# A change to a kernel

A Trainium2 kernel in raw Bass. Each change is traced through the code before it is run; then its result is given, and at the end why.

## The inputs

From the reference program:

~~~python
kernel_name = 'mk_gnn_resnorm_d2_gnn_r16_fe69d6'
_drawn_inputs = setup_inputs
def setup_inputs(seed: int=0):
    np.random.seed(seed)
    _w = jnp.asarray
    def _rec_inputs():
        import jax
        import jax.numpy as jnp
        _gk = jax.random.key(seed)
        x = -0.0004402 + 1 * jax.random.normal(jax.random.fold_in(_gk, 1), (6250, 16), jnp.float32)
        src = jax.random.randint(jax.random.fold_in(_gk, 2), (200000,), 0, 6250, jnp.int32)
        dst = jax.random.randint(jax.random.fold_in(_gk, 3), (200000,), 0, 6250, jnp.int32)
        _o = jnp.argsort(dst, stable=True)
        src = src[_o]
        dst = dst[_o]
        edge_attr_16 = -3.57403e-05 + 0.999761 * jax.random.normal(jax.random.fold_in(_gk, 12), (200000, 16), jnp.float32)
        return (x, src, dst, edge_attr_16)
    x, src, dst, edge_attr_16 = _rec_inputs()
    def _L0_gnn_setup():
        import jax, jax.numpy as jnp
        import numpy as np
        N_NODES = 1875
        N_EDGES = 18750
        IN_FEATS = 16
        OUT_FEATS = 16
        EDGE_DIM = 16
        key = jax.random.key(seed)
        ks = jax.random.split(key, 8)
        feat = jax.random.normal(ks[0], (N_NODES, IN_FEATS), dtype=jnp.float32)
        efeat = jax.random.normal(ks[1], (N_EDGES, EDGE_DIM), dtype=jnp.float32)
        W_msg = jax.random.normal(ks[2], (EDGE_DIM, IN_FEATS * OUT_FEATS), dtype=jnp.float32) * 0.1
        b_msg = jnp.zeros((IN_FEATS * OUT_FEATS,), dtype=jnp.float32)
        W_attn = jax.random.normal(ks[3], (EDGE_DIM, IN_FEATS * OUT_FEATS), dtype=jnp.float32) * 0.1
        b_attn = jnp.zeros((IN_FEATS * OUT_FEATS,), dtype=jnp.float32)
        src = jax.random.randint(ks[4], (N_EDGES,), 0, N_NODES, dtype=jnp.int32)
        dst = jax.random.randint(ks[5], (N_EDGES,), 0, N_NODES, dtype=jnp.int32)
        return {'feat': feat, 'efeat': efeat, 'W_msg': W_msg, 'b_msg': b_msg, 'W_attn': W_attn, 'b_attn': b_attn, 'src': src, 'dst': dst}
    _L0_gnn_all = _L0_gnn_setup()
    _L0_gnn_in = {k: v for k, v in _L0_gnn_all.items() if k in ('W_msg', 'b_msg', 'W_attn', 'b_attn')}
    del _L0_gnn_all
    def _L1_gnn_setup():
        import jax, jax.numpy as jnp
        import numpy as np
        N_NODES = 6250
        N_EDGES = 200000
        D_FEAT = 16
        key = jax.random.key(seed)
        k1, k2, k3 = jax.random.split(key, 3)
        x = jax.random.normal(k1, (N_NODES, D_FEAT), dtype=jnp.float32)
        edge_index = jax.random.randint(k2, (2, N_EDGES), 0, N_NODES, dtype=jnp.int64)
        edge_attr = jax.random.normal(k3, (N_EDGES, D_FEAT), dtype=jnp.float32)
        return {'x': x, 'edge_index': edge_index, 'edge_attr': edge_attr}
    _L1_gnn_all = _L1_gnn_setup()
    _L1_gnn_in = {k: v for k, v in _L1_gnn_all.items() if k in ()}
    del _L1_gnn_all
    return {'x': x, 'src': src, 'dst': dst, 'edge_attr_16': edge_attr_16, 'L0_gnn_W_msg': _L0_gnn_in['W_msg'], 'L0_gnn_b_msg': _L0_gnn_in['b_msg'], 'L0_gnn_W_attn': _L0_gnn_in['W_attn'], 'L0_gnn_b_attn': _L0_gnn_in['b_attn']}
def setup_inputs(seed=0):
    import zlib
    import numpy as np
    out = dict(_drawn_inputs(seed))
    spreads = {'L0_gnn_b_msg': (0.0, 0.1), 'L0_gnn_b_attn': (0.0, 0.1)}
    factors = {}
    for name, (base, spread) in spreads.items():
        noise = np.random.default_rng([zlib.crc32(name.encode()), seed]).standard_normal(out[name].shape)
        drawn = base * np.exp(spread * noise) if base else spread * noise
        out[name] = jnp.asarray(drawn.astype(out[name].dtype))
    for name, factor in factors.items():
        out[name] = (out[name] * factor).astype(out[name].dtype)
    return out
~~~

## The kernel

This version passes the check below. Parts that the changes do not touch are left out, as marked.

~~~python
import concourse.bass as bass
from concourse import mybir
from contextlib import ExitStack
N = 6250
E = 200000
L = 8
NC = 49
NP = 128 * NC
EB = 512
# ... lines 10 to 21 stand in the diff
K = 100
# ... lines 23 to 28 stand in the diff
    RECD = nc.dram_tensor("rec_d", [EP, RW], i32, kind="Internal").ap()
    RTD = nc.dram_tensor("rt_d", [NR, 4], f32, kind="Internal").ap()
    NIDD = nc.dram_tensor("nid_d", [NR + 2], f32, kind="Internal").ap()
    E0D = nc.dram_tensor("e0_d", [NR], f32, kind="Internal").ap()
# ... lines 33 to 38 stand in the diff
        def sb(name, shape, dt=f32):
            return ctx.enter_context(nc.sbuf_tensor(name, shape, dt))
        def sem(name):
            return ctx.enter_context(nc.semaphore(name))
# ... lines 43 to 46 left out
        IDB = sb("IDB", [128, 128], bf16)
# ... lines 48 to 54 left out
        EM = sb("EM", [128, 3, L * 512])
# ... lines 56 to 68 left out
        GI = sb("GI", [128, NC], i32)
        G1 = sb("G1", [128, NC])
        G2 = sb("G2", [128, NC])
        G3 = sb("G3", [128, NC])
# ... lines 73 to 78 stand in the diff
        F5 = EM[:, 2, 2880:3840].rearrange("p (w c) -> p w c", w=4)
# ... lines 80 to 90 left out
        TC = sb("TC", [120, 2, 128])
# ... lines 92 to 95 left out
        E0 = sb("E0", [128, RC], i32)
# ... lines 97 to 120 stand in the diff
        MF = sb("MF", [128, 256])
# ... lines 122 to 127 left out
        EV = sb("EV", [128, 3, L * 16])
        GC = 7
# ... lines 130 to 137 left out
        RSH = sb("RSH", [128, 2, RC + 1])
# ... lines 139 to 146 stand in the diff
        ST = sb("ST", [128, 4, NC])
        RCN2 = sb("RCN2", [128, NC])
        PW = ctx.enter_context(nc.psum_tensor("PW", [128, 4, 512], f32))
        PTB = ctx.enter_context(nc.psum_tensor("PTB", [128, L * 128], bf16))
# ... lines 151 to 171 stand in the diff
            rows_of_all = eng.alloc_register(f"rows_{eng.engine.value}")
            eng.wait_ge(S["v_pc"], 1)
# ... lines 174 to 184 left out
        def _(sp):
            sp.dma_start(CS[:, :], cst).then_inc(S["d_cs"], 16)
# ... lines 187 to 204 stand in the diff
            for k, part in enumerate((0, 0, 0, 1, 1, 2)):
                sp.dma_start(WS[16 * k:16 * k + 16, :], WH[0:16, part, :]).then_inc(S["d_w2"], 16)
            for k in range(3):
# ... lines 208 to 223 stand in the diff
                sp.dma_start(DTD[128 * u:128 * u + 128, :], DNS[:, u % 4, :]).then_inc(d_st[u % 4], 16)
            def masks(t, nt):
                if t < nt:
                    if t >= 3:
# ... lines 228 to 233 stand in the diff
                        for k in range(2):
                            sp.dma_start(FLD[k, 120 * h:120 * h + 120].unsqueeze(1), FLT[:, h, k:k + 1])\
                              .then_inc(S["d_fl"], 16)
                if t == 6:
                    sp.wait_ge(S["d_fl"], 64)
                    for h in range(2):
                        for k in range(2):
                            sp.dma_start(FLG2[:, k, h, :], FLD[k:k + 1, :].broadcast_to([128, RC])).then_inc(S["d_fg"], 16)
                if t == 8:
                    sp.dma_start(tiles[:, NS:RC, :], DI[:, :].unsqueeze(1).broadcast_to([128, RC - NS, DW])).then_inc(S["d_ini"], 16)
# ... lines 244 to 247 left out
            def stored(nt):
                for u in range(nt - 3, nt):
                    store(u)
                for b in range(4):
                    sp.wait_ge(d_st[b], 16 * len(range(b, nt, 4)))
# ... lines 253 to 257 left out
            sp.wait_ge(S["a_fx"], 1)
            sp.dma_start(DTD[NR:NR + RC, :].rearrange("(h t) w -> t h w", h=2), FXS[:, :, :]).then_inc(S["d_fx"], 16)
            sp.wait_ge(S["v_fin"], 1)
            sp.dma_start(out[0:127 * NC, :].rearrange("(p c) k -> p c k", c=NC), Y2[0:127, :, :]).then_inc(S["d_out"], 16)
            sp.dma_start(out[127 * NC:N, :].unsqueeze(0), Y2[127:128, 0:N - 127 * NC, :]).then_inc(S["d_out"], 16)
            sp.wait_ge(S["d_out"], 32)
        @block.gpsimd
        def _(g):
            g.memset(FLW[:, :], 0.0).then_inc(S["g_m"], 1)
            g.wait_ge(S["g_m"], 1)
            flv = FLW[:, :].rearrange("p (i a o) -> p i a o", a=2, o=16)
            g.memset(M1[:, :], -1.0).then_inc(S["g_m"], 1)
            g.memset(DI[:, :], 0.0).then_inc(S["g_m"], 1)
            g.wait_ge(S["g_m"], 3)
# ... lines 272 to 296 stand in the diff
            g.dma_start(NIDD[1:NR + 1].rearrange("(p c) -> p c", c=RC), RN[:, :]).then_inc(S["d_s1"], 16)
            g.dma_start(NIDD[0:1].unsqueeze(0), SENT[:, 0:1]).then_inc(S["d_s1"], 16)
            g.dma_start(NIDD[NR + 1:NR + 2].unsqueeze(0), SENT[:, 1:2]).then_inc(S["d_s1"], 16)
# ... lines 300 to 302 left out
            g.dma_start(TN[:, :, 0:128], v0).then_inc(S["d_tl"], 16)
# ... lines 304 to 349 stand in the diff
            g.wait_ge(S["v_gi"], 1)
            g.wait_ge(S["d_fx"], 16)
            g.wait_ge(S["d_ini"], 32)
            for c in range(NC):
                q = c // GC
                if c % GC == 0 and q >= 2:
                    g.wait_ge(S["v_e"], 5 * (q - 2) + 5)
                    g.wait_ge(S["a_r"], 2 * (q - 2) + 2)
                g.indirect_dma_start(DTT[:, q % 2, c % GC, :], None, DTD,
                                     bass.IndirectOffsetOnAxis(ap=GI[:, c:c + 1], axis=0)).then_inc(d_dt[q % 2], 16)
        @block.scalar
        def _(a):
            a.wait_ge(S["d_w"], 16)
# ... lines 363 to 399 stand in the diff
                 .then_inc(S["a_u"], 1)
# ... lines 401 to 414 stand in the diff
                    evac(t + 1)
                    product(t + 1)
                if t < nt:
                    a.wait_ge(S["v_scan"], 2 * t + 2)
                    a.activation(MC[:, t, :].rearrange("p (h k) -> p h k", k=2),
                                 MT[:, t % 2, :].rearrange("p (h r) -> p h r", r=128)[:, :, 0:128:127], ACT.Copy)\
                     .then_inc(S["a_mc"], 1)
                    e = EM[:, t % 3, :].rearrange("p (x a o) -> p x a o", a=2, o=16)
                    a.wait_ge(S["v_sub"], t + 1)
# ... lines 424 to 431 stand in the diff
                    u = t - 1
                    a.wait_ge(S["p_sum"], u + 1)
# ... lines 434 to 442 stand in the diff
            for k in range(4):
                a.wait_ge(S["v_ex"], k + 1)
                a.activation(SCR[8 + k], SCR[4 + k], ACT.Exp).then_inc(S["a_ex"], 1)
            a.wait_ge(S["p_fx"], 1)
            a.activation(FXS[:, :, :], PW[0:120, :, :].rearrange("p (h b) w -> p h (b w)", h=2)[:, :, 0:DW], ACT.Copy)\
             .then_inc(S["a_fx"], 1)
            for g in range(NG):
                a.wait_ge(d_dt[g % 2], 16 * GC * (g // 2 + 1))
                d = DTT[:, g % 2, :, 0:512].rearrange("p c (a i o) -> p c a i o", a=2, o=16)
                if g >= 1:
                    a.wait_ge(S["a_r"], 2 * g)
                a.activation(LN.rearrange("p (c i o) -> p c i o", i=16, o=16), d[:, :, 0, :, :], ACT.Ln)\
                 .then_inc(S["a_r"], 1)
                a.wait_ge(S["a_r"], 2 * g + 1)
                if g >= 1:
                    a.wait_ge(S["v_e"], 5 * (g - 1) + 3)
                a.activation(RR, LN, ACT.Exp, scale=-1.0).then_inc(S["a_r"], 1)
            for k in range(2):
                a.wait_ge(S["v_var"], k + 1)
                a.activation(ST[:, 2, :], ST[:, 1, :], ACT.Sqrt).then_inc(S["a_z"], 1)
        @block.tensor
        def _(pe):
            pe.wait_ge(S["d_cs"], 16)
            pe.wait_ge(S["v_p"], 1)
            pe.matmul(PMB[:, 0:NB], ONE, FF[:, :], start=True, stop=True).then_inc(S["p_f"], 1)
            pe.wait_ge(S["v_p"], 3)
            pe.matmul(PMB[:, 0:1], TRI, INC[:, NC - 1:NC], start=True, stop=True)
            pe.wait_ge(S["g_m"], 11)
            pe.matmul(PMB[0:1, 1:2], INC[:, NC - 1:NC], DI[:, 0:1], start=True, stop=True).then_inc(S["p_o"], 1)
            pe.wait_ge(S["v_p"], 4)
            pe.transpose(PMB[0:4, 0:128], F4[:, :, RC - 1], IDN).then_inc(S["p_x"], 1)
            pe.wait_ge(S["v_p"], 5)
            pe.transpose(PMB[:, 0:4], CX[:, 0:128], CS[0:4, 0:4]).then_inc(S["p_y"], 1)
            pe.wait_ge(S["d_tl"], 64)
            for h in range(2):
                for k, a in enumerate((TN[:, :, 1:129], TE, TC)):
                    b = (PMB, PDN)[h]
                    pe.transpose(b[:, 128 * k:128 * k + 120], a[:, h, :], CS[0:120, 0:120]).then_inc(S["p_t"], 1)
# ... lines 481 to 498 stand in the diff
                    i = pe.matmul(PW[:, j % 4, :], LT[:, t % 2, 128 * j:128 * j + 128], WS[:, :], start=True, stop=True)
                i.then_inc(S["p_W"], 1)
# ... lines 501 to 509 stand in the diff
                    if j == 4:
                        pe.wait_ge(S["v_gm"], 2 * t + 2)
                    em = EM[:, t % 3, 512 * j:512 * j + 512].rearrange("p (i a o) -> p a i o", a=2, o=16)
                    i = pe.matmul(PDN[:, 0:512], U[:, t % 3, :], em, start=(j == 0), stop=(j == L - 1))
                    if j == L - 1:
                        i.then_inc(S["p_sum"], 1)
            def products(t, nt):
# ... lines 517 to 526 left out
                    pe.transpose(PMB[:, 128:256], MX[:, 128:256], IDN).then_inc(S["p_mT"], 1)
# ... lines 528 to 539 stand in the diff
            T(0)
# ... lines 541 to 559 left out
        def _(v):
# ... lines 561 to 567 left out
            v.tensor_copy(IDB[:, :], IDN).then_inc(S["v_id"], 1)
            v.wait_ge(S["d_f"], 16)
            v.tensor_copy(FF[:, :], FI[:, :]).then_inc(S["v_p"], 1)
            v.wait_ge(S["a_w"], 1)
# ... lines 572 to 597 stand in the diff
                for c in range(5 * g5, 5 * g5 + 5):
                    link(v.tensor_scalar(JK[:, 0:NB], FB[:, :], NVAL[:, c:c + 1], None, ALU.is_lt, ALU.add,
                                         accum_out=BC[:, c:c + 1]))
# ... lines 601 to 615 stand in the diff
            link(v.tensor_copy(TI[:, :], T1[:, :]))
            link(v.tensor_scalar(TJ[:, :], TI[:, :], 3, None, ALU.logical_shift_right))
            link(v.tensor_copy(NRW[:, :], TJ[:, :]))
            v.wait_ge(S["g_m"], 11)
            i = v.tensor_tensor_scan(INC[:, :], NRW[:, :], ZR[:, 0:NC], 0.0, ALU.add, ALU.add)
            i.then_inc(S["v_p"], 2)
            v.wait_ge(S["v_p"], 3)
# ... lines 623 to 626 left out
            link(v.tensor_scalar(NV[:, :, 3], T1[:, :], OFF[:, 0:1], None, ALU.add))
            link(v.tensor_copy(NV[:, :, 0], NVAL[:, 0:NC]))
            link(v.tensor_copy(NV[:, :, 1], SS[:, 0:49]))
# ... lines 630 to 636 stand in the diff
# ... lines 637 to 649 left out
            v.tensor_copy(GI[:, :], G1[:, :]).then_inc(S["v_gi"], 1)
# ... lines 651 to 654 left out
            v.tensor_copy(CY[:, :], F4[:, :, RC - 1]).then_inc(S["v_p"], 1)
            v.wait_ge(S["p_x"], 1)
            link(v.tensor_copy(CT[:, :], PMB[0:4, 0:128]))
            v.tensor_tensor_scan(CX[:, 1:129], CT[:, :], CT[:, :], -1.0, ALU.max, ALU.max).then_inc(S["v_p"], 1)
# ... lines 659 to 664 left out
            link(v.tensor_tensor(R1[:, :], F5[:, 2, :], R2[:, :], ALU.subtract))
            v.tensor_scalar(RCN[:, :], R1[:, :], float(L), 0.0, ALU.min, ALU.max).then_inc(S["v_rr"], 1)
            v.wait_ge(S["v_rr"], 1)
# ... lines 668 to 674 stand in the diff
            v.tensor_tensor(mk[:, :, 1, :], TN[:, :, 1:129], TN[:, :, 0:128], ALU.not_equal).then_inc(S["v_tr"], 1)
            v.tensor_tensor(mk[:, :, 3, :], TN[:, :, 1:129], TN[:, :, 2:130], ALU.not_equal).then_inc(S["v_tr"], 1)
            v.wait_ge(S["v_tr"], 3)
            v.tensor_scalar(mk[:, :, 1, :], mk[:, :, 1, :], BIG, None, ALU.mult).then_inc(S["v_tr"], 1)
            v.tensor_scalar(mk[:, :, 3, :], mk[:, :, 3, :], BIG, None, ALU.mult).then_inc(S["v_tr"], 1)
            v.wait_ge(S["v_tr"], 5)
            v.memset(mk[:, :, 1, 0:1], BIG).then_inc(S["v_tr"], 1)
            v.memset(mk[:, :, 3, 127:128], BIG).then_inc(S["v_tr"], 1)
            v.wait_ge(S["v_tr"], 7)
            v.tensor_copy(mk[:, :, 2, :], mk[:, :, 1, :]).then_inc(S["v_tr"], 1)
            v.tensor_copy(mk[:, :, 4, :], mk[:, :, 3, :]).then_inc(S["v_tr"], 1)
# ... lines 686 to 691 stand in the diff
                b = (PMB, PDN)[h]
                for k, a in enumerate((NID, E0, CNT)):
                    v.tensor_copy(a[:, 120 * h:120 * h + 120], b[:, 128 * k:128 * k + 120]).then_inc(S["v_tr"], 1)
# ... lines 695 to 718 stand in the diff
                    v.tensor_tensor(m4, ea[:, 0:64, :], ea[:, 64:128, :], ALU.max).then_inc(S["v_tree"], 1)
# ... lines 720 to 725 left out
                def gm(u, h):
# ... lines 727 to 732 stand in the diff
                    v.wait_ge(S["p_mT"], t + 1)
                    v.tensor_tensor_scan(MF[:, :], MK[:, b, 128:384], PMB[:, 0:256], BIG, ALU.add, ALU.max)\
                     .then_inc(S["v_scan"], 1)
                    v.wait_ge(S["v_scan"], 2 * t + 1)
                    if t >= 2:
                        v.wait_ge(S["a_mc"], t - 1)
                    v.tensor_tensor_scan(MT[:, e, :][:, ::-1], MK[:, b, 384:640][:, ::-1], MF[:, :][:, ::-1], BIG,
                                         ALU.add, ALU.max).then_inc(S["v_scan"], 1)
                if t >= 1:
                    gm(t - 1, 1)
                if t < nt:
# ... lines 744 to 746 left out
                    v.tensor_tensor(x[:, :, :, 0, :], x[:, :, :, 0, :], mb.unsqueeze(1).broadcast_to([128, L, 16, 16]),
                                    ALU.subtract).then_inc(S["v_sub"], 1)
            def summed(nt):
                v.wait_ge(S["v_gm"], 2 * nt)
                v.wait_ge(S["a_mc"], nt)
                v.wait_ge(S["p_sum"], nt)
# ... lines 753 to 762 left out
            v.tensor_tensor(SCR[4], SCR[0], SCR[2], ALU.subtract).then_inc(S["v_ex"], 1)
# ... lines 764 to 826 left out
def kernel(**inputs):
# ... lines 828 to 830 left out
    x, ea = np.asarray(inputs["x"]), np.asarray(inputs["edge_attr_16"])
    src, dst = np.asarray(inputs["src"]), np.asarray(inputs["dst"])
    xt = np.concatenate([x, np.ones((N, 16), x.dtype)])
# ... lines 834 to 859 left out
~~~

## The check

Each version is built for the chip and then run in the instruction-level simulator with its race detector on. The run must end, and the outputs must be finite and agree with the reference within bounds. A version can fail by a data race, a semaphore race, a deadlock, NaN or inf, wrong values, a read of memory that it has not written, or a refusal by the build. The simulator fills memory that was never written with NaN and refuses most reads of bytes that still belong to an earlier tile.

## Change 1, to the kernel above

~~~diff
--- before.py
+++ after.py
@@ -10,12 +10,15 @@
 NB = 391
 EC = 1563
 EP = 128 * EC
+CH = 32
+NQ = 49
+LEAD = 8
 NT = 239
 NS = 218
 T0 = NS - 2
 RC = 240
 NR = 128 * RC
-RW = 41
+RW = 80
 DW = 640
 MW = 640
 ZROW = NR + RC
@@ -23,6 +26,7 @@
 BIG = -1.0e35
 NONE = 100000.0
 PADS = -1.0e25
+LOW = -3.0e38
 def gnn_kernel(nc, xt, dst, src, ea, wc, cst, out):
     f32, bf16, i32 = mybir.dt.float32, mybir.dt.bfloat16, mybir.dt.int32
     ALU, ACT, AX = mybir.AluOpType, mybir.ActivationFunctionType, mybir.AxisListType
@@ -33,6 +37,7 @@
     CND = nc.dram_tensor("cn_d", [NR], f32, kind="Internal").ap()
     MKD = nc.dram_tensor("mk_d", [RC, MW], f32, kind="Internal").ap()
     FLD = nc.dram_tensor("fl_d", [2, RC], f32, kind="Internal").ap()
+    FLGD = nc.dram_tensor("flg_d", [RC, L * 128], bf16, kind="Internal").ap()
     DTD = nc.dram_tensor("dt_d", [ZROW + 1, DW], f32, kind="Internal").ap()
     ctx = ExitStack()
     with ctx:
@@ -73,6 +78,7 @@
         GJ = sb("GJ", [128, NC], i32)
         GK = sb("GK", [128, NC], i32)
         ZR = sb("ZR", [128, RC])
+        FLGT = EM[0:120, 0, 0:1024].bitcast(bf16).rearrange("p (h j r) -> p h j r", h=2, j=L)
         M1 = EM[:, 2, 0:960]
         RT = EM[:, 2, 960:1920].rearrange("p (c w) -> p c w", w=4)
         F4 = EM[:, 2, 1920:2880].rearrange("p (w c) -> p w c", w=4)
@@ -97,24 +103,20 @@
         CNT = sb("CNT", [128, RC])
         INV = EM[:, 0, 2176:4096].rearrange("p (c j) -> p c j", j=L)
         VAL = sb("VAL", [128, RC, L])
-        INI = sb("INI", [128, RC, L], i32)
-        FLG = sb("FLG", [128, RC, L], bf16)
+        FLO = sb("FLO", [128, RC, L])
         DI = sb("DI", [128, DW])
         WF = sb("WF", [17, 512])
         WH = sb("WH", [17, 3, 512], bf16)
         WD = sb("WD", [17, 512])
         FLW = sb("FLW", [1, 512], bf16)
         WS = sb("WS", [K, 512], bf16)
-        CH = 48
-        chunks = [(o, min(CH, EC - o)) for o in range(0, EC, CH)]
-        XI = EM[:, 0, 0:3 * CH * 16].rearrange("p (b c k) -> p b c k", b=3, k=16)
+        chunks = [(4096 * q, min(CH, EC - CH * q)) for q in range(NQ)]
+        XI = sb("XI", [128, 2, CH, 16])
+        XD = sb("XD", [128, CH, 16])
         SR = sb("SR", [128, EC], i32)
-        XD = EM[:, 0, 3 * CH * 16:5 * CH * 16].rearrange("p (b c k) -> p b c k", b=2, k=16)
-        RB = sb("RB", [128, 3, CH, RW], i32)
+        RB = sb("RB", [128, 2, CH, RW], i32)
         REC = sb("REC", [128, 3, L * RW], i32)
-        IX = sb("IX", [128, 3, L], i32)
-        H = sb("H", [128, 3, L * 16])
-        XP = sb("XP", [128, 2, L, K], bf16)
+        HM = sb("HM", [128, 2, L * 16])
         LT = sb("LT", [K, 2, L * 128], bf16)
         MA = sb("MA", [128, 1024])
         MX = sb("MX", [128, 256])
@@ -139,8 +141,8 @@
         CSH = sb("CSH", [128, 3, 2, RC + 1])
         RBF = RB[:, :, :, :].rearrange("p b c w -> p (b c w)").bitcast(f32)
         LN, TP = RBF[:, 0:256 * GC], RBF[:, 256 * GC:512 * GC]
-        FT, SA = (RBF[:, 512 * GC + 16 * NC * k:512 * GC + 16 * NC * k + 16 * NC].rearrange("p (c k) -> p c k", k=16)
-                  for k in range(2))
+        VALF = VAL[:, :, :].rearrange("p c j -> p (c j)")
+        FT, SA = (VALF[:, 16 * NC * k:16 * NC * k + 16 * NC].rearrange("p (c k) -> p c k", k=16) for k in range(2))
         XN = sb("XN", [128, NC, 16])
         Y = sb("Y", [128, NC, 16])
         Y2 = sb("Y2", [128, NC, 16])
@@ -151,21 +153,21 @@
         PMB = ctx.enter_context(nc.psum_tensor("PMB", [128, 512], f32))
         PDN = ctx.enter_context(nc.psum_tensor("PDN", [128, 1024], f32))
         names = """d_cs d_f d_w d_w2 d_sr d_i0 d_ini d_sc0 d_rl d_s1 d_tl d_mkd d_out d_xn d_fl d_fg d_lr d_fx
-            v_id v_p v_pc v_q v_blk v_rr v_tr v_rb v_w v_x1 v_x3 v_gi
+            v_hm v_id v_p v_pc v_q v_blk v_rr v_tr v_rb v_w v_gi
             v_mult v_tree v_rmax v_scan v_gm v_sub v_ex v_fx v_e v_var v_fin
             p_f p_o p_x p_y p_t p_T p_W p_mT p_S p_MB p_sum p_lr p_fx
-            a_w a_hi a_mid a_fs a_xp a_T a_exp a_mc a_dn a_z a_u a_r a_m a_ex a_fx
-            g_m g_idx g_ev""".split()
+            a_w a_hi a_mid a_fs a_T a_exp a_mc a_dn a_z a_u a_r a_m a_ex a_fx
+            g_m g_ev g_x1 g_x3""".split()
         S = {n: sem(n) for n in names}
-        d_xi = [sem(f"d_xi{i}") for i in range(3)]
-        d_ro = [sem(f"d_ro{i}") for i in range(3)]
+        d_xi = [sem(f"d_xi{i}") for i in range(2)]
+        d_hg = [sem(f"d_hg{i}") for i in range(2)]
+        d_ro = [sem(f"d_ro{i}") for i in range(2)]
         d_bl = [sem(f"d_bl{i}") for i in range(8)]
         d_rec = [sem(f"d_rec{i}") for i in range(3)]
-        d_h = [sem(f"d_h{i}") for i in range(3)]
         d_mk = [sem(f"d_mk{i}") for i in range(3)]
+        d_flg = [sem(f"d_flg{i}") for i in range(2)]
         d_st = [sem(f"d_st{i}") for i in range(4)]
         d_dt = [sem(f"d_dt{i}") for i in range(2)]
-        nq = len(chunks)
         def runs(eng, step, finish):
             for t in range(T0):
                 step(t, NT)
@@ -187,18 +189,27 @@
             sp.dma_start(FI[:, :], dst.rearrange("(b e) -> e b", e=EB)[0:1, :],
                          allow_slow_non_contiguous=True).then_inc(S["d_f"], 16)
             sp.dma_start(WF[:, :], wc).then_inc(S["d_w"], 16)
-            sp.dma_start(SR[:, :], src.rearrange("(p c) -> p c", c=EC)).then_inc(S["d_sr"], 16)
-            eav = ea.rearrange("(p c) k -> p c k", c=EC)
-            recv = RECD.rearrange("(p c) w -> p c w", c=EC)
+            sp.dma_start(SR[:, 0:CH * (NQ - 1)].rearrange("p (q c) -> p q c", c=CH),
+                         src[0:4096 * (NQ - 1)].rearrange("(q p c) -> p q c", p=128, c=CH)).then_inc(S["d_sr"], 16)
+            sp.dma_start(SR[:, CH * (NQ - 1):EC], src[4096 * (NQ - 1):EP].rearrange("(p c) -> p c", p=128))\
+              .then_inc(S["d_sr"], 16)
             def load(q):
                 o, n = chunks[q]
-                if q >= 3:
-                    sp.wait_ge(S["a_hi"], q - 2)
-                    sp.wait_ge(S["a_fs"], 2 * (q - 3) + 2)
-                    sp.wait_ge(S["v_x1"], q - 2)
-                sp.dma_start(XI[:, q % 3, 0:n, :], eav[:, o:o + n, :]).then_inc(d_xi[q % 3], 16)
-            for q in range(3):
-                load(q)
+                if q >= 2:
+                    sp.wait_ge(S["a_hi"], q - 1)
+                    sp.wait_ge(S["a_fs"], q - 1)
+                    sp.wait_ge(S["g_x1"], q - 1)
+                sp.dma_start(XI[:, q % 2, 0:n, :], ea[o:o + 128 * n, :].rearrange("(p c) k -> p c k", p=128))\
+                  .then_inc(d_xi[q % 2], 16)
+            def record(q):
+                o, n = chunks[q]
+                sp.wait_ge(S["a_fs"], q + 1)
+                sp.wait_ge(S["g_x3"], q + 1)
+                sp.wait_ge(d_hg[q % 2], 16 * CH * (q // 2) + 16 * n)
+                sp.dma_start(RECD[o:o + 128 * n, :].rearrange("(p c) w -> p c w", p=128), RB[:, q % 2, 0:n, :])\
+                  .then_inc(d_ro[q % 2], 16)
+            load(0)
+            load(1)
             sp.wait_ge(S["a_w"], 2)
             sp.wait_ge(S["v_w"], 2)
             sp.wait_ge(S["g_m"], 11)
@@ -208,16 +219,12 @@
                 sp.dma_start(WS[96 + k:97 + k, :], WH[16:17, k, :]).then_inc(S["d_w2"], 16)
             sp.dma_start(WS[99:100, :], FLW[:, :]).then_inc(S["d_w2"], 16)
             sp.dma_start(RTD.rearrange("(p c) w -> p (c w)", c=RC), M1[:, :]).then_inc(S["d_i0"], 16)
-            for q, (o, n) in enumerate(chunks):
-                sp.wait_ge(S["a_mid"], q + 1)
-                sp.wait_ge(S["a_fs"], 2 * q + 2)
-                sp.wait_ge(S["v_x3"], q + 1)
-                sp.dma_start(recv[:, o:o + n, :], RB[:, q % 3, 0:n, :]).then_inc(d_ro[q % 3], 16)
-                if q + 3 < nq:
-                    load(q + 3)
+            record(0)
+            load(2)
+            record(1)
             sp.dma_start(DTD[ZROW:ZROW + 1, :], DI[0:1, :]).then_inc(S["d_ini"], 16)
             tiles = DTD[0:NR, :].rearrange("(t r) w -> r t w", r=128)
-            sp.wait_ge(S["d_mkd"], 16)
+            sp.wait_ge(S["d_mkd"], 32)
             sp.dma_start(XN[:, :, :], xt[0:NP, :].rearrange("(p c) k -> p c k", c=NC)).then_inc(S["d_xn"], 16)
             def store(u):
                 sp.wait_ge(S["a_dn"], u + 1)
@@ -228,6 +235,15 @@
                         sp.wait_ge(S["v_scan"], 2 * (t - 3) + 2)
                         sp.wait_ge(S["a_u"], 2 * (t - 2))
                     sp.dma_start(MK[:, t % 3, :], MKD[t:t + 1, :].broadcast_to([128, MW])).then_inc(d_mk[t % 3], 16)
+                if t >= 1:
+                    if t >= 3:
+                        sp.wait_ge(S["p_W"], 4 * (t - 3) + 4)
+                    sp.dma_start(LT[99:100, (t - 1) % 2, :], FLGD[t - 1:t, :]).then_inc(d_flg[(t - 1) % 2], 16)
+                if t % 4 == 2:
+                    if 2 <= (t + 2) // 4 < NQ:
+                        record((t + 2) // 4)
+                    if (t + 10) // 4 < NQ:
+                        load((t + 10) // 4)
                 if t == 4:
                     sp.wait_ge(S["v_tr"], 12)
                     for h in range(2):
@@ -272,25 +288,60 @@
             g.memset(DI[:, 0:256], 1.0).then_inc(S["g_m"], 1)
             g.memset(flv[:, :, 0, :], PADS).then_inc(S["g_m"], 1)
             g.memset(ZR[:, :], 0.0).then_inc(S["g_m"], 1)
-            g.memset(XP[:, :, :, 96:99], 1.0).then_inc(S["g_m"], 1)
+            g.wait_ge(S["g_m"], 6)
+            g.memset(LT[96:99, :, :], 1.0).then_inc(S["g_m"], 1)
+            g.wait_ge(S["g_m"], 7)
             g.memset(CX[:, 0:1], -1.0).then_inc(S["g_m"], 1)
             g.memset(MC[:, :, :], 0.0).then_inc(S["g_m"], 1)
             g.memset(RSH[:, :, 0:1], 0.0).then_inc(S["g_m"], 1)
             g.memset(CSH[:, :, :, 0:1], 0.0).then_inc(S["g_m"], 1)
+            g.wait_ge(S["d_sr"], 32)
+            def feats(q, c0, c1):
+                if q >= 2 and c0 == 0:
+                    g.wait_ge(d_ro[q % 2], 16 * (q // 2))
+                for c in range(c0, min(c1, chunks[q][1])):
+                    g.indirect_dma_start(RB[:, q % 2, c, 64:80].bitcast(f32), None, xt,
+                                         bass.IndirectOffsetOnAxis(ap=SR[:, CH * q + c:CH * q + c + 1], axis=0))\
+                     .then_inc(d_hg[q % 2], 16)
+            def diff(q):
+                n = chunks[q][1]
+                g.wait_ge(S["a_hi"], q + 1)
+                if q >= 1:
+                    g.wait_ge(S["g_x3"], q)
+                g.tensor_tensor(XD[:, 0:n, :], XI[:, q % 2, 0:n, :], RB[:, q % 2, 0:n, 24:32].bitcast(bf16),
+                                ALU.subtract).then_inc(S["g_x1"], 1)
+            def low(q):
+                n = chunks[q][1]
+                g.wait_ge(S["a_mid"], q + 1)
+                g.tensor_tensor(RB[:, q % 2, 0:n, 16:24].bitcast(bf16), XD[:, 0:n, :],
+                                RB[:, q % 2, 0:n, 32:40].bitcast(bf16), ALU.subtract).then_inc(S["g_x3"], 1)
+            feats(0, 0, 6)
             dv = dst.rearrange("(b e) -> b e", e=EB)
             for c in range(50):
+                if c == 8:
+                    feats(0, 6, CH)
+                    diff(0)
+                if c == 16:
+                    low(0)
+                if c == 24:
+                    diff(1)
+                if c == 32:
+                    low(1)
                 g.wait_ge(S["v_q"], c // 5 + 1)
                 if c >= 8:
                     g.wait_ge(S["v_blk"], c - 7)
                 g.indirect_dma_start(BF[:, c % 8, :], None, dv,
                                      bass.IndirectOffsetOnAxis(ap=QI[:, c:c + 1], axis=0)).then_inc(d_bl[c % 8], 16)
+            feats(1, 0, 8)
             g.wait_ge(S["v_pc"], 1)
             g.wait_ge(S["d_i0"], 16)
             for c in range(NC):
                 g.indirect_dma_start(RTD, bass.IndirectOffsetOnAxis(ap=SI[:, c:c + 1], axis=0), NV[:, c, :], None,
                                      bounds_check=NR - 1, oob_is_err=False).then_inc(S["d_sc0"], 16)
+            feats(1, 8, 16)
             g.wait_ge(S["d_sc0"], 16 * NC)
             g.dma_start(RT[:, :, :], RTD.rearrange("(p c) w -> p c w", c=RC)).then_inc(S["d_rl"], 16)
+            feats(1, 16, 24)
             g.wait_ge(S["v_rr"], 3)
             g.dma_start(E0D.rearrange("(p c) -> p c", c=RC), RE[:, :]).then_inc(S["d_s1"], 16)
             g.dma_start(CND.rearrange("(p c) -> p c", c=RC), RCN[:, :]).then_inc(S["d_s1"], 16)
@@ -304,46 +355,42 @@
             g.dma_start(TN[:, :, 128:130], v1[:, :, 126:128]).then_inc(S["d_tl"], 16)
             g.dma_start(TE[:, :, :], E0D.rearrange("(h t r) -> t h r", h=2, r=128)).then_inc(S["d_tl"], 16)
             g.dma_start(TC[:, :, :], CND.rearrange("(h t r) -> t h r", h=2, r=128)).then_inc(S["d_tl"], 16)
+            feats(1, 24, CH)
             g.wait_ge(S["v_tr"], 9)
             g.dma_start(MKD.rearrange("(h t) r -> t h r", h=2), MKT[:, :, :]).then_inc(S["d_mkd"], 16)
-            g.wait_ge(S["d_mkd"], 16)
+            g.wait_ge(S["v_rb"], 1)
+            g.dma_start(FLGD.rearrange("(h t) (j r) -> t h j r", h=2, j=L), FLGT).then_inc(S["d_mkd"], 16)
+            g.wait_ge(S["d_mkd"], 32)
             g.wait_ge(S["v_tr"], 18)
-            for b in range(3):
-                g.wait_ge(d_ro[b], 16 * len(range(b, nq, 3)))
             def rows(t):
+                if t % 4 == 0 and t // 4 < NQ:
+                    g.wait_ge(d_ro[t // 4 % 2], 16 * (t // 8 + 1))
                 if t >= 3:
-                    g.wait_ge(S["a_xp"], 4 * (t - 3) + 4)
+                    g.wait_ge(S["p_T"], t - 2)
+                    g.wait_ge(S["v_hm"], t - 2)
+                    g.wait_ge(S["g_ev"], t - 2)
                 g.indirect_dma_start(REC[:, t % 3, :], None, RECD,
                                      bass.IndirectOffsetOnAxis(ap=E0[:, t:t + 1], axis=0)).then_inc(d_rec[t % 3], 16)
             def gathers(t, nt):
                 if t >= nt:
                     return
                 b = t % 3
-                if t >= 2:
-                    g.wait_ge(S["g_idx"], t - 1)
-                    g.wait_ge(S["g_ev"], t - 1)
                 if t + 1 < nt:
                     rows(t + 1)
+                q, part = (t + LEAD) // 4, (t + LEAD) % 4
+                if q < NQ:
+                    feats(q, 8 * part, 8 * part + 8)
+                    if part == 0:
+                        diff(q)
+                    if part == 3:
+                        low(q)
                 g.wait_ge(d_rec[b], 16 * (t // 3 + 1))
-                rec = REC[:, b, :].rearrange("p (j w) -> p j w", w=RW)
-                if t == 0:
-                    g.wait_ge(S["v_rb"], 1)
-                if t >= 3:
-                    g.wait_ge(d_h[b], 128 * (t // 3))
-                g.tensor_tensor(IX[:, b, :].unsqueeze(2), rec[:, :, 40:41], INI[:, t, :].unsqueeze(2), ALU.add)\
-                    .then_inc(S["g_idx"], 1)
-                g.wait_ge(S["g_idx"], t + 1)
-                if t >= 3:
-                    g.wait_ge(S["v_mult"], 4 * (t - 3) + 4)
-                    g.wait_ge(S["a_m"], t - 2)
-                for j in range(L):
-                    g.indirect_dma_start(H[:, b, 16 * j:16 * j + 16], None, xt,
-                                         bass.IndirectOffsetOnAxis(ap=IX[:, b, j:j + 1], axis=0)).then_inc(d_h[b], 16)
                 if t == 0:
                     g.wait_ge(S["v_rb"], 3)
                 if t >= 3:
                     g.wait_ge(S["p_S"], t - 2)
-                g.tensor_tensor(EV[:, t % 3, :].rearrange("p (j k) -> p j k", k=16), rec[:, :, 0:16].bitcast(f32),
+                rec = REC[:, b, :].rearrange("p (j w) -> p j w", w=RW)
+                g.tensor_tensor(EV[:, b, :].rearrange("p (j k) -> p j k", k=16), rec[:, :, 0:16].bitcast(f32),
                                 VAL[:, t, :].unsqueeze(2).broadcast_to([128, L, 16]), ALU.mult).then_inc(S["g_ev"], 1)
             rows(0)
             runs(g, gathers, lambda nt: None)
@@ -363,37 +410,30 @@
             a.activation(WH[:, 0, :], WF[:, :], ACT.Copy).then_inc(S["a_w"], 1)
             a.wait_ge(S["v_w"], 1)
             a.activation(WH[:, 1, :], WD[:, :], ACT.Copy).then_inc(S["a_w"], 1)
-            a.wait_ge(S["d_sr"], 16)
+            def split(q):
+                n, b = chunks[q][1], q % 2
+                a.wait_ge(d_xi[b], 16 * (q // 2 + 1))
+                if q >= 2:
+                    a.wait_ge(d_ro[b], 16 * (q // 2))
+                his = RB[:, b, 0:n, 16:64].bitcast(bf16).rearrange("p c (k h x) -> p c k h x", k=3, h=2)[:, :, :, 1, :]
+                a.activation(his, XI[:, b, 0:n, :].unsqueeze(2).broadcast_to([128, n, 3, 16]), ACT.Copy)\
+                 .then_inc(S["a_hi"], 1)
+                a.activation(RB[:, b, 0:n, 0:16].bitcast(f32), XI[:, b, 0:n, :], ACT.Copy).then_inc(S["a_fs"], 1)
             def mid(q):
                 n = chunks[q][1]
-                a.wait_ge(S["v_x1"], q + 1)
-                a.activation(RB[:, q % 3, 0:n, 24:32].bitcast(bf16), XD[:, q % 2, 0:n, :], ACT.Copy).then_inc(S["a_mid"], 1)
-            for q, (o, n) in enumerate(chunks):
-                b = q % 3
-                a.wait_ge(d_xi[b], 16 * (q // 3 + 1))
-                if q >= 3:
-                    a.wait_ge(d_ro[b], 16 * (q // 3))
-                a.activation(RB[:, b, 0:n, 16:24].bitcast(bf16), XI[:, b, 0:n, :], ACT.Copy).then_inc(S["a_hi"], 1)
-                if q >= 1:
-                    mid(q - 1)
-                a.activation(RB[:, b, 0:n, 0:16].bitcast(f32), XI[:, b, 0:n, :], ACT.Copy).then_inc(S["a_fs"], 1)
-                a.copy(RB[:, b, 0:n, 40:41], SR[:, o:o + n].unsqueeze(2)).then_inc(S["a_fs"], 1)
-            mid(nq - 1)
-            def expand(t):
-                a.wait_ge(d_rec[t % 3], 16 * (t // 3 + 1))
-                if t >= 2:
-                    a.wait_ge(S["p_T"], t - 1)
-                rec = REC[:, t % 3, :].rearrange("p (j w) -> p j w", w=RW)
-                x = XP[:, t % 2, :, :]
-                a.activation(x[:, :, 0:48], rec[:, :, 16:40].bitcast(bf16), ACT.Copy).then_inc(S["a_xp"], 1)
-                a.activation(x[:, :, 48:80], rec[:, :, 16:32].bitcast(bf16), ACT.Copy).then_inc(S["a_xp"], 1)
-                a.activation(x[:, :, 80:96], rec[:, :, 16:24].bitcast(bf16), ACT.Copy).then_inc(S["a_xp"], 1)
-                a.activation(x[:, :, 99:100], FLG[:, t, :].unsqueeze(2), ACT.Copy).then_inc(S["a_xp"], 1)
+                a.wait_ge(S["g_x1"], q + 1)
+                mids = RB[:, q % 2, 0:n, 32:64].bitcast(bf16).rearrange("p c (k h x) -> p c k h x", k=2, h=2)[:, :, :, 0, :]
+                a.activation(mids, XD[:, 0:n, :].unsqueeze(2).broadcast_to([128, n, 2, 16]), ACT.Copy)\
+                 .then_inc(S["a_mid"], 1)
+            split(0)
+            split(1)
+            mid(0)
+            mid(1)
             def evac(t):
                 a.wait_ge(S["p_T"], t + 1)
                 if t >= 2:
                     a.wait_ge(S["p_W"], 4 * (t - 2) + 4)
-                a.activation(LT[:, t % 2, :], PTB[0:K, :], ACT.Copy).then_inc(S["a_T"], 1)
+                a.activation(LT[0:96, t % 2, :], PTB[0:96, :], ACT.Copy).then_inc(S["a_T"], 1)
             def same(t):
                 a.wait_ge(d_mk[t % 3], 16 * (t // 3 + 1))
                 a.activation(UA[:, :], MK[:, t % 3, 0:128], ACT.Abs, bias=NID[:, t:t + 1], scale=-1.0)\
@@ -401,14 +441,14 @@
                 a.wait_ge(S["a_u"], 2 * t + 1)
                 a.activation(U[:, t % 3, :], UA[:, :], ACT.Relu, bias=1.0, scale=-1.0).then_inc(S["a_u"], 1)
                 a.wait_ge(S["a_u"], 2 * t + 2)
-            a.wait_ge(S["v_rb"], 2)
             a.wait_ge(S["g_m"], 11)
             def product(t):
-                a.wait_ge(d_h[t % 3], 128 * (t // 3 + 1))
+                a.wait_ge(S["v_hm"], t + 1)
                 a.wait_ge(S["p_W"], 4 * t + 2)
-                for i in range(16):
-                    x = a.activation(EM[:, t % 3, 1536 + 32 * i:1568 + 32 * i], PW[:, 3, 32 * i:32 * i + 32], ACT.Copy,
-                                     scale=H[:, t % 3, 48 + i:49 + i])
+                for i in range(32):
+                    x = a.activation(EM[:, t % 3, 1024 + 32 * i:1056 + 32 * i],
+                                     PW[:, 2 + i // 16, 32 * (i % 16):32 * (i % 16) + 32], ACT.Copy,
+                                     scale=HM[:, t % 2, 32 + i:33 + i])
                 x.then_inc(S["a_m"], 1)
             def weights(t, nt):
                 if t + 1 < nt:
@@ -424,8 +464,10 @@
                     for h in range(2):
                         v = e[:, 64 * h:64 * h + 64, 0, :]
                         a.activation(v, v, ACT.Exp).then_inc(S["a_exp"], 1)
-                if t + 2 < nt:
-                    expand(t + 2)
+                if t % 4 == 2 and (t + 10) // 4 < NQ:
+                    split((t + 10) // 4)
+                if t % 4 == 0 and 2 <= (t + 8) // 4 < NQ:
+                    mid((t + 8) // 4)
                 if t + 1 < nt:
                     same(t + 1)
                 if t >= 1:
@@ -434,9 +476,8 @@
                     if u >= 4:
                         a.wait_ge(d_st[u % 4], 16 * (u // 4))
                     a.activation(DNS[:, u % 4, :], PDN[:, 0:DW], ACT.Copy).then_inc(S["a_dn"], 1)
-            expand(0)
             evac(0)
-            expand(1)
+            split(2)
             same(0)
             product(0)
             runs(a, weights, lambda nt: None)
@@ -481,18 +522,21 @@
             pe.wait_ge(S["d_w2"], 160)
             pe.wait_ge(S["v_id"], 1)
             def T(t):
-                pe.wait_ge(S["a_xp"], 4 * t + 4)
+                pe.wait_ge(d_rec[t % 3], 16 * (t // 3 + 1))
                 if t >= 1:
                     pe.wait_ge(S["a_T"], t)
                 for j in range(L):
-                    i = pe.transpose(PTB[0:K, 128 * j:128 * j + 128], XP[:, t % 2, j, :], IDB[:, :])
+                    i = pe.transpose(PTB[0:96, 128 * j:128 * j + 128],
+                                     REC[:, t % 3, RW * j + 16:RW * j + 64].bitcast(bf16), IDB[:, :])
                 i.then_inc(S["p_T"], 1)
             def W(t, k):
                 if k == 0:
                     pe.wait_ge(S["a_T"], t + 1)
-                m = 4 * t + k
-                if m >= 2:
-                    pe.wait_ge(S["v_mult"], m - 1)
+                    pe.wait_ge(d_flg[t % 2], 16 * (t // 2 + 1))
+                if k < 2 and t >= 1:
+                    pe.wait_ge(S["v_mult"], 3 * t - 1 + k)
+                if k == 2:
+                    pe.wait_ge(S["v_mult"], 3 * t + 1)
                 if k == 3:
                     pe.wait_ge(S["a_m"], t + 1)
                 for j in (2 * k, 2 * k + 1):
@@ -501,9 +545,9 @@
             def gsum(t, *slots):
                 for j in slots:
                     if j == 0:
-                        pe.wait_ge(S["v_gm"], 2 * t + 1)
                         if t >= 1:
                             pe.wait_ge(S["a_dn"], t)
+                        pe.wait_ge(S["v_gm"], 2 * t + 1)
                         pe.wait_ge(S["g_ev"], t + 1)
                         pe.matmul(PDN[:, 512:DW], U[:, t % 3, :], EV[:, t % 3, :], start=True, stop=True)\
                           .then_inc(S["p_S"], 1)
@@ -528,12 +572,14 @@
                 if t + 1 < nt:
                     W(t + 1, 0)
                     W(t + 1, 1)
+                if t >= 1:
+                    gsum(t - 1, 0)
                 if t < nt:
                     pe.wait_ge(S["v_scan"], 2 * t + 2)
                     pe.transpose(PMB[:, 256:384], MT[:, t % 2, 0:128], IDN)
                     pe.transpose(PMB[:, 384:512], MT[:, t % 2, 128:256], IDN).then_inc(S["p_MB"], 1)
                 if t >= 1:
-                    gsum(t - 1, 0, 1, 2, 3)
+                    gsum(t - 1, 1, 2, 3)
             def last(nt):
                 gsum(nt - 1, 4, 5, 6, 7)
             pe.wait_ge(S["v_tr"], 18)
@@ -572,26 +618,6 @@
             v.tensor_tensor(WD[:, :], WF[:, :], WH[:, 0, :], ALU.subtract).then_inc(S["v_w"], 1)
             v.wait_ge(S["a_w"], 2)
             v.tensor_tensor(WH[:, 2, :], WD[:, :], WH[:, 1, :], ALU.subtract).then_inc(S["v_w"], 1)
-            def diff(q):
-                n = chunks[q][1]
-                v.wait_ge(S["a_hi"], q + 1)
-                if q >= 2:
-                    v.wait_ge(S["v_x3"], q - 1)
-                v.tensor_tensor(XD[:, q % 2, 0:n, :], XI[:, q % 3, 0:n, :], RB[:, q % 3, 0:n, 16:24].bitcast(bf16),
-                                ALU.subtract).then_inc(S["v_x1"], 1)
-            def low(q):
-                n = chunks[q][1]
-                v.wait_ge(S["a_mid"], q + 1)
-                v.tensor_tensor(RB[:, q % 3, 0:n, 32:40].bitcast(bf16), XD[:, q % 2, 0:n, :],
-                                RB[:, q % 3, 0:n, 24:32].bitcast(bf16), ALU.subtract).then_inc(S["v_x3"], 1)
-            def parts(n):
-                for _ in range(n):
-                    if done[0] < nq:
-                        diff(done[0])
-                    if 1 <= done[0] <= nq:
-                        low(done[0] - 1)
-                    done[0] += 1
-            done = [0]
             v.wait_ge(S["p_f"], 1)
             link(v.tensor_copy(FB[:, :], PMB[:, 0:NB]))
             for g5 in range(10):
@@ -601,15 +627,11 @@
                 s = slice(5 * g5, 5 * g5 + 5)
                 link(v.tensor_scalar(QF[:, s], BC[:, s], 1.0, 0.0, ALU.subtract, ALU.max))
                 v.tensor_copy(QI[:, s], QF[:, s]).then_inc(S["v_q"], 1)
-                if g5 in (0, 1, 3, 5, 7):
-                    parts(1)
             for c in range(50):
                 v.wait_ge(d_bl[c % 8], 16 * (c // 8 + 1))
                 v.tensor_scalar(JK[:, :], BF[:, c % 8, :], NVAL[:, c:c + 1], None, ALU.is_lt, ALU.add,
                                 accum_out=CB[:, c:c + 1]).then_inc(S["v_blk"], 1)
                 v.wait_ge(S["v_blk"], c + 1)
-                if c % 6 == 5:
-                    parts(1)
             link(v.scalar_tensor_tensor(SS[:, :], QF[:, :], float(EB), CB[:, :], ALU.mult, ALU.add))
             link(v.tensor_tensor(DG[:, :], SS[:, 1:50], SS[:, 0:49], ALU.subtract))
             link(v.tensor_scalar(T1[:, :], DG[:, :], 7.0, None, ALU.add))
@@ -630,7 +652,6 @@
             link(v.tensor_copy(NV[:, :, 2], SS[:, 1:50]))
             link(v.tensor_scalar(T1[:, :], NRW[:, :], 0.0, NONE, ALU.is_equal, ALU.mult))
             v.tensor_tensor(SI[:, :], T1[:, :], NV[:, :, 3], ALU.add).then_inc(S["v_pc"], 1)
-            parts(15)
             link(v.tensor_tensor(G1[:, :], NV[:, :, 3], NRW[:, :], ALU.add))
             link(v.tensor_scalar(G1[:, :], G1[:, :], -1.0, 0.0, ALU.add, ALU.max))
             link(v.tensor_copy(GJ[:, :], NV[:, :, 3]))
@@ -668,7 +689,6 @@
             link(v.scalar_tensor_tensor(R1[:, :], R3[:, :], -1.0, R2[:, :], ALU.mult, ALU.mult))
             v.tensor_tensor(RE[:, :], R2[:, :], R1[:, :], ALU.add).then_inc(S["v_rr"], 1)
             v.scalar_tensor_tensor(RN[:, :], R3[:, :], float(N), F5[:, 0, :], ALU.mult, ALU.max).then_inc(S["v_rr"], 1)
-            parts(nq + 1 - done[0])
             v.wait_ge(S["d_tl"], 64)
             mk = MKT[:, :, :].rearrange("t h (k r) -> t h k r", k=5)
             v.tensor_copy(mk[:, :, 0, :], TN[:, :, 1:129]).then_inc(S["v_tr"], 1)
@@ -686,6 +706,9 @@
             v.tensor_tensor(FLT[:, :, 0:1], TN[:, :, 1:2], TN[:, :, 0:1], ALU.is_equal).then_inc(S["v_tr"], 1)
             v.tensor_tensor(FLT[:, :, 1:2], TN[:, :, 128:129], TN[:, :, 1:2], ALU.is_equal).then_inc(S["v_tr"], 1)
             v.wait_ge(S["v_tr"], 11)
+            for j in range(L):
+                x = v.tensor_scalar(FLGT[:, :, j, :], TC[:, :, :], float(j), None, ALU.is_le)
+            x.then_inc(S["v_rb"], 1)
             v.tensor_tensor(FLT[:, :, 1:2], FLT[:, :, 1:2], FLT[:, :, 0:1], ALU.mult).then_inc(S["v_tr"], 1)
             for h in range(2):
                 v.wait_ge(S["p_t"], 3 * h + 3)
@@ -695,24 +718,31 @@
             v.wait_ge(S["v_tr"], 18)
             link(v.tensor_tensor(INV[:, :, :], IO8.unsqueeze(1).broadcast_to([128, RC, L]),
                                  CNT[:, :].unsqueeze(2).broadcast_to([128, RC, L]), ALU.is_ge))
-            v.tensor_scalar(INI[:, :, :], INV[:, :, :], float(N), None, ALU.mult).then_inc(S["v_rb"], 1)
-            v.tensor_copy(FLG[:, :, :], INV[:, :, :]).then_inc(S["v_rb"], 1)
             v.tensor_scalar(VAL[:, :, :], INV[:, :, :], -1.0, 1.0, ALU.mult, ALU.add).then_inc(S["v_rb"], 1)
+            v.wait_ge(S["v_rb"], 2)
+            v.scalar_tensor_tensor(FLO[:, :, :], VAL[:, :, :], LOW, INV[:, :, :], ALU.mult, ALU.add).then_inc(S["v_rb"], 1)
+            v.wait_ge(S["v_rb"], 3)
+            def feat(t):
+                if t >= 2:
+                    v.wait_ge(S["a_m"], t - 1)
+                v.wait_ge(d_rec[t % 3], 16 * (t // 3 + 1))
+                h = REC[:, t % 3, :].rearrange("p (j w) -> p j w", w=RW)[:, :, 64:80].bitcast(f32)
+                v.tensor_tensor(HM[:, t % 2, :].rearrange("p (j k) -> p j k", k=16), h,
+                                FLO[:, t, :].unsqueeze(2).broadcast_to([128, L, 16]), ALU.max).then_inc(S["v_hm"], 1)
+            feat(0)
             def scans(t, nt):
                 b, e = t % 3, t % 2
                 if t < nt:
                     v.wait_ge(d_mk[b], 16 * (t // 3 + 1))
                     if t >= 3:
                         v.wait_ge(S["p_sum"], t - 2)
-                    v.wait_ge(d_h[b], 128 * (t // 3 + 1))
-                    for k in range(4):
-                        n = 1 if k == 1 else 2
+                    for k in (0, 2, 3):
                         v.wait_ge(S["p_W"], 4 * t + k + 1)
-                        w = PW[:, 2 * (k % 2):2 * (k % 2) + n, :].rearrange("p j (i c) -> p (j i) c", c=32)
-                        hb = H[:, b, 32 * k:32 * k + 16 * n].unsqueeze(2).broadcast_to([128, 16 * n, 32])
-                        v.tensor_tensor(EM[:, b, 1024 * k:1024 * k + 512 * n].rearrange("p (x c) -> p x c", c=32), w, hb,
+                        w = PW[:, 2 * (k % 2):2 * (k % 2) + 2, :].rearrange("p j (i c) -> p (j i) c", c=32)
+                        hb = HM[:, e, 32 * k:32 * k + 32].unsqueeze(2).broadcast_to([128, 32, 32])
+                        v.tensor_tensor(EM[:, b, 1024 * k:1024 * k + 1024].rearrange("p (x c) -> p x c", c=32), w, hb,
                                         ALU.mult).then_inc(S["v_mult"], 1)
-                    v.wait_ge(S["v_mult"], 4 * t + 4)
+                    v.wait_ge(S["v_mult"], 3 * t + 3)
                     v.wait_ge(S["a_m"], t + 1)
                     ea = EM[:, b, :].rearrange("p (x a o) -> p x a o", a=2, o=16)[:, :, 0, :]
                     m4 = MA[:, :].rearrange("p (x o) -> p x o", o=16)
@@ -727,6 +757,8 @@
                     v.wait_ge(S["a_exp"], 2 * u + h + 1)
                     x = EM[:, u % 3, 2048 * h:2048 * h + 2048].rearrange("p (x a o) -> p x a o", a=2, o=16)
                     v.tensor_tensor(x[:, :, 1, :], x[:, :, 1, :], x[:, :, 0, :], ALU.mult).then_inc(S["v_gm"], 1)
+                if t + 1 < nt:
+                    feat(t + 1)
                 if t >= 1:
                     gm(t - 1, 0)
                 if t < nt:
~~~

### Trace

1. The hunks in order.
 - Constants: `CH = 32`, `NQ = 49`, `LEAD = 8`, `RW` 41→80, `LOW`.
 - `FLGD` in DRAM and `FLGT` over `EM[0:120, 0, 0:1024]` are new.
 - `INI`, `FLG`, `IX`, `H` and `XP` go. `FLO` and `HM` arrive. `XI` and `XD` get their own space. `RB` has two slots and `REC` is wider.
 - `FT, SA` move onto `VAL`.
 - Semaphores: `d_h`, `a_xp`, `g_idx`, `v_x1` and `v_x3` go. `v_hm`, `d_hg`, `d_flg`, `g_x1` and `g_x3` come.
 - SP: `SR` layout, `load`, `record`, flag row into `LT[99]`, records spread over the tiles.
 - GpSimd: `LT` memset, `feats`/`diff`/`low`, `rows` with per-chunk waits.
 - ACT: `split`/`mid`, `evac` of 96 rows, `product` of 32 scales on banks 2 and 3.
 - PE: transposes straight from `REC`, new `W` waits, `gsum` slot 0 earlier.
 - Vector: splitting removed, `FLGT`, `FLO`, `feat`, three multiplies per tile instead of four.

2. Space, bytes per partition. XI +4096, XD +2048, RB 23616→20480, REC 3936→7680, H 1536→HM 1024, IX −96, INI −7680, FLO +7680, FLG −3840, XP −3200. The net is −896, so it fits. `RBF` has 5120 words and 512*7 = 3584 are used. `VALF` has 1920 and 1568 are used.

3. Chunks. q=0 covers edges 0..4095. q=24 starts at 98304. q=48 starts at 196608 with n = 1563−1536 = 27, and 196608+3456 = 200064 = EP. A row r of tile t starts no later than edge 8r, so tile t ends by edge 1024t+1023. Tiles 4q..4q+3 need only chunks up to q. `g.wait_ge(d_ro[t // 4 % 2], 16 * (t // 8 + 1))` asks 16 at t=0, 16 on slot 1 at t=4, and 400 at t=192. Even chunks 0..48 are 25 records, which is 400. The `E0` value of unused rows depends partly on lines left out.

4. Operand order in the contraction. The words 16:64 hold low, hi, mid, hi, mid, hi: `his` picks h=1 (24, 40, 56) and `mids` picks 32 and 48. WS parts are `(0, 0, 0, 1, 1, 2)`, giving low·0, hi·0, mid·0, hi·1, mid·1, hi·2. These are the same six products in another order. Rows 96:99 are 1.0 and row 99 is the flag. `FLGT` is `TC <= j`, the former `j >= CNT`, at column 128j+r. Correct.

5. Does `max(h, FLO)` damage values? For a valid slot FLO = −3e38, so h stays. For an invalid slot FLO = 1, giving max(h,1) ≥ 1. The logit is then at most about −1e25 and its exp is 0 beside any valid slot. Values hold.

6. PSUM slots. W(t,1) fills banks 2 and 3, and `product` reads them after `p_W` 4t+2. W(t,3) waits `a_m` t+1. W(t,2) waits `v_mult` 3t+1. W(t+1,0) waits 3t+2 and W(t+1,1) waits 3t+3. With t=0 and t=1 every bank is released by its reader before it is rewritten.

7. `LT`. masks(t) writes row 99 of slot (t−1)%2 after `p_W` 4(t−3)+4, the end of W(t−3), the last reader. `evac` writes rows 0:96 only. The memset at partition 96 is covered by `pe.wait_ge(S["g_m"], 11)`; the count is still 11. How far SP runs past nt sits in lines 174 to 184, which are left out.

8. Chunk pipeline, q=3. Load at masks(2), split in weights(2), `feats` in gathers(4..7), diff in 4, mid in weights(4), low in gathers(7), record at masks(10), first reader rows(12). `split(3)` waits `d_ro[1]` 16, from record(1) in the prologue. `XD` is rewritten only after `g_x3` q, and low(q−1) itself followed mid(q−1). `d_hg` asks 16*32*(q//2)+16n, the full count each time, and the next chunk on that slot waits for `d_ro`. No cycle appears in the printed lines.

9. `REC` reuse. rows(t) waits `p_T`, `v_hm` and `g_ev` at t−2, which are all three readers of tile t−3. `FLGT` is read by the DMA before `d_mkd` 32. The flag load, `d_flg`, W(0,0) and the first write of `EM[:,0]` follow in that chain.

10. `HM` is a new buffer, so who orders its write with its reads? Writer: Vector `feat(t)`, `.then_inc(S["v_hm"], 1)`. Readers: ACT `product(t)` after `a.wait_ge(S["v_hm"], t + 1)`, and Vector's multiplies with `hb = HM[:, e, 32 * k:32 * k + 32]`. The old code had `v.wait_ge(d_h[b], 128 * (t // 3 + 1))` before the multiplies. That line is gone and no `v.wait_ge(S["v_hm"], ...)` stands in its place.

11. Does something else order them at t=0? Vector issues `feat(0)`, then in scans(0) waits `d_mk[0]` 16 and `p_W` 1, then the k=0 multiply. `d_mk[0]` comes from SP's masks(0), which does not wait on `v_hm`. `p_W` 1 comes from W(0,0), which waits `a_T` 1 and `d_flg[0]` 16. `a_T` 1 comes from evac(0) after T(0), which waits `d_rec[0]`. `d_flg[0]` comes from masks(1). None passes through `v_hm`: product(0) waits on it, but W(0,0) does not wait on product(0). feat(0) and T(0) both start from `d_rec[0]`, as parallel branches.

12. Is being on one engine enough? The Trainium skill's Vector engine page says the DRAIN does not make a same-engine read-after-write safe, and that a semaphore or one intervening DVE op removes the hazard. At t=0 no Vector instruction is printed between feat(0) and the multiply. The neighbouring code waits on its own semaphore for just this, e.g. `v.wait_ge(S["v_rb"], 3)` before `feat` reads `FLO`, and `v.wait_ge(S["v_mult"], 3 * t + 3)`.

13. For t=1, feat(1) is followed in scans(0) by two scans and `v.wait_ge(S["v_scan"], 2 * t + 1)`, a later Vector instruction's completion, so the pair is separated. At t=0, k=3 is also covered, through `a_m` 1 and W(0,3). The exposed read is k=0 of tile 0, with k=2 only behind it in issue order.

14. Weighing. Chunk counts, banks, `REC`, `LT`, space and values close on the printed lines. The open place is the first `HM` read: written by feat(0), read by the next Vector instruction, with no wait linking them. The forecast is a data race reported on `HM` at tile 0. The doubts are whether the detector treats this same-engine pair as ordered, and SP's tail in unseen lines, a lesser chance of a hang.

Verdict before the run: it fails with a data race (chance of passing: 34 in 100).

### Result

The version failed with a data race.

~~~text
RaceCondition: Single-core race (core 0)
READ(HM) without proper synchronization with prior op WRITE(HM) which is DVE instruction #205, but this READ is only synchronized with DVE instructions through #204.
Prior Instruction I-33177 : DVE TensorTensor wait:S[d_rec0]>=16 out=[dt.float32@HM_set:[[256, 128], [1, 128]]] in=[dt.float32@REC_set+64:[[1920, 128], [80, 8], [1, 16]], dt.float32@FLO_set:[[1920, 128], [1, 8], [0, 16]]] op=AluOpType.max  update:S[v_hm]++1
Current Instruction I-33180 : DVE TensorTensor wait:S[p_W]>=1 out=[dt.float32@EM_set:[[12288, 128], [1, 1024]]] in=[dt.float32@PW_set:[[2048, 128], [1, 1024]], dt.float32@HM_set:[[256, 128], [1, 32], [0, 32]]] op=AluOpType.mult  update:S[v_mult]++1
~~~

## Trying a fix

Steps 10 to 12 found this fault: WRITE(HM), DVE #205, is `feat(0)` bumping `v_hm`; the READ is the k=0 multiply of `scans(0)`, waiting only for `p_W` 1. The repair supplies the `v_hm` wait per tile, which also states the order for later tiles.

~~~diff
--- before.py
+++ after.py
@@ -737,4 +737,5 @@
                     if t >= 3:
                         v.wait_ge(S["p_sum"], t - 2)
+                    v.wait_ge(S["v_hm"], t + 1)
                     for k in (0, 2, 3):
                         v.wait_ge(S["p_W"], 4 * t + k + 1)
~~~

`feat(t)` brings `v_hm` to t+1 and is issued before `scans(t)` reaches its multiplies, so the wait is met without a new cycle and orders all three reads of `HM`. No space or count changes. The remaining risk is a fault hidden behind the first one: `rows` reads `RECD` while later chunks are still being written, and the SP tail for the last flag row likely rests on left-out lines. A pass is more likely than not. Chance of passing: 69 in 100.

The patched version passed the check.

The run confirms that the one wait cures the fault; the patched version was not run on a chip. The message shows `p_W` 1 as the wait on the k=0 multiply itself; `scans(0)` also passes `v.wait_ge(d_mk[b], 16 * (t // 3 + 1))` before it, which does not order `feat(0)` either. Nothing of the change is given up. One wait for 1 after the call `feat(0)` would also order that read. The worry over the SP tail rested on left-out lines.

## Why change 1 failed

The rule: a Vector instruction that reads what the previous one wrote needs a wait that covers that write, or an explicit drain; queue order is not enough, as the message and the Trainium skill's Vector engine page show. Before the change, DMA gathers filled `H`, and the `d_h` wait protected the multiplies.

Chip harm is unclear: the page measured stale reads for a `[P,1]` operand and a tile's tail, and here the PE and ACT chain may outlast `feat(0)`, though nothing guarantees it.

The trace in hindsight. The forecast was right. Steps 10 to 12 decided it.

Step 13 is false in "with k=2 only behind it in issue order". W(0,2) waits `S["v_mult"]` for 3*0+1 = 1, the completion of the k=0 multiply, so `p_W` 3 carries a completion of a Vector instruction later than `feat(0)`. The finding on k=0 stands.

Step 9 is false where it puts the first write of `EM[:,0]` behind the flag load: Vector writes `INV`, at `EM[:, 0, 2176:4096]`, without waiting for `d_mkd` or `d_flg`. Those columns are not the ones of `FLGT`, so no fault follows.

Step 14's first doubt is settled: the checker does flag this same-engine pair. Its second, the SP tail in left-out lines, is settled for the simulator by the patched version, which changes nothing there. Steps 3 and 7 also rested partly on left-out lines.

To carry over. When a buffer filled by DMA becomes one that the reading engine writes itself, and the old DMA wait is removed, check the first trip for a wait on the new writer's semaphore, or on a completion that comes after that writer's. Later trips may be covered by completion waits that the first trip lacks.
